# A change to a kernel

A Trainium2 kernel in Tile for eight cores. Each change is traced through the code before it is run; then its result is given, and at the end why.

## The inputs

From the reference program:

~~~python
kernel_name = 'mk_xattn_ffn_d1_seqx_r4_a0ad05'
~~~

The reference program's inputs, by name, type and shape, before any split over the cores:

~~~text
x: bfloat16 [4, 1024, 256]
ctx_1024: bfloat16 [4, 77, 256]
L0_xattn_Wq: bfloat16 [256, 256]
L0_xattn_Wkv: bfloat16 [256, 512]
L0_xattn_Wout: bfloat16 [256, 256]
L0_xattn_bout: bfloat16 [256]
L0_ffn_w_fc: bfloat16 [1024, 256]
L0_ffn_b_fc: bfloat16 [1024]
L0_ffn_w_proj: bfloat16 [256, 1024]
L0_ffn_b_proj: bfloat16 [256]
~~~

## The kernel

This version passes the check below. Parts that the changes do not touch are left out, as marked.

~~~python
import concourse.bass as bass
from concourse import mybir
F32 = mybir.dt.float32
BF = mybir.dt.bfloat16
F16 = mybir.dt.float16
I32 = mybir.dt.int32
ALU = mybir.AluOpType
ACTF = mybir.ActivationFunctionType
AX = mybir.AxisListType
N_CTX = 77
EPS = 1e-5
TINY = 2.0 ** -126
LOGIT_BOUND = 60.0
EARLY = 2
BIAS1 = {'v1': 88, 'v3': -11, 'flag': 50, 'stat3': 26, 'post2': 49, 'v00': 117, 'stat2': 32, 'vc': 37, '': 37, 'x0': 31, 'v0': 62, 'fc1': 96, 'unit': 26, 'fc0': -8, 'sq': 42, 'sums': -22, 'v2': 140, 'head1': 31, 'head3': 13, 'post1': 15, 'weights': 47, 'head2': 42, 'gelu': -6, 'post0': 44}
BIAS2 = {'sums': 40, 'ffn0': 36, 'last': 57, 'ffn2': 24, 'unit': 34, 'ffn1': 28}
NEG = -1e30
def input_shard_spec():
    batch = ("core_a", "core_b")
    every = ("core_a", "core_b", "hbm")
    return {
        "x": (batch, None, None),
        "ctx_1024": (batch, None, None),
        "L0_ffn_w_fc": (every, None),
        "L0_ffn_w_proj": (None, every),
    }
class Op:
    def __init__(self, eng, dur, fn, deps, key, alloc, free):
        self.eng, self.dur, self.fn, self.deps, self.key = eng, dur, fn, list(deps), key
        self.alloc, self.free, self.start, self.after = alloc, free, None, None
class Graph:
    SLOTS = {"m": 3, "s": 2, "o": 1, "p": 4, "pp": 2}
    LOOKAHEAD = 0.12
    def __init__(self):
        self.ops, self.tag = [], ""
    def add(self, eng, dur, fn, deps=(), key=0.0, alloc=None, free=None):
        op = Op(eng, dur, fn, [d for d in deps if d is not None], key, alloc, free)
        op.tag = self.tag
        self.ops.append(op)
        return op
    def chain(self, parts, deps, key, alloc=None):
        a = None
        for dur, fn in parts:
            a = self.add("PE", dur, fn, [*deps, a] if a is None else [a], key, alloc)
            alloc = None
        return a
    def emit_plain(self):
        for op in self.ops:
            op.fn()
    def rank(self, hints, bias):
        after = {id(op): [] for op in self.ops}
        for op in self.ops:
            for d in [*op.deps, op.after]:
                if d is not None and id(d) in after:
                    after[id(d)].append(op)
        for a, b in hints:
            after[id(a)].append(b)
        tail = {}
        def walk(op):
            if id(op) not in tail:
                tail[id(op)] = op.dur + max((walk(n) + (0.2 if n.eng != op.eng else 0.0) for n in after[id(op)]), default=0.0)
            return tail[id(op)]
        for op in self.ops:
            op.key = -walk(op) - bias.get(op.tag, 0.0)
    def emit(self, busy=None, held=None, filler=None):
# ... lines 66 to 70 left out
        todo = list(self.ops)
        own = {"ACT": 0.1, "DVE": 0.13, "POOL": 0.1}
        order = []
        while todo:
# ... lines 75 to 102 left out
        order.sort(key=lambda op: op.start)
# ... lines 104 to 115 left out
def kernel(tc, ins, outs):
# ... lines 117 to 120 left out
    GROUPS = [list(range(8))]
    vec, act, pool, pe, sync = nc.vector, nc.scalar, nc.gpsimd, nc.tensor, nc.sync
    consts = tc.tile_pool(name="consts", bufs=1)
    work = tc.tile_pool(name="work", bufs=3)
    pbuf = tc.tile_pool(name="pbuf", bufs=4)
    psS = tc.tile_pool(name="psS", bufs=2, space=bass.MemoryType.PSUM)
    psO = tc.tile_pool(name="psO", bufs=1, space=bass.MemoryType.PSUM)
    psM = tc.tile_pool(name="psM", bufs=3, space=bass.MemoryType.PSUM)
    with consts as cp, work as wp, pbuf as pp, psS as sp, psO as op_, psM as mp:
        def ctile(shape, dt, name):
            return cp.tile(shape, dt, name=name)
        def stile():
            return sp.tile([128, 2, 512], F32, name="s")
# ... lines 134 to 168 left out
        wk0 = ctile([128, 2, 16, 32], BF, "wk0")
# ... lines 170 to 175 left out
        kT = ctile([128, 4, 9 * 128], BF, "kT")
        xT = ctile([128, 2, 8 * 128], F16, "xT")
        cT = ctile([128, 2, 128], BF, "cT")
# ... lines 179 to 182 left out
        NPART = 2
        ppart = [ctile([128, 16, 128], BF, f"ppart{i}") for i in range(NPART)]
        zind = ctile([128, 92], BF, "zind")
        pm = ctile([128, 65], BF, "pm")
# ... lines 187 to 201 left out
        flag = ctile([1, 1], I32, "flag")
        pscr = [ctile([128, 8, 128], BF, f"pscr{i}") for i in range(2)]
        xTv = xT[:].rearrange("p k (t m two) -> p k t m two", t=8, two=2)
        def rstd_act(dst, var, bias):
            act.activation(dst, var, ACTF.Ln, bias=bias)
            act.activation(dst, dst, ACTF.Exp, scale=-0.5)
        def stats(t0, t1):
            st = wp.tile([128, 8, 6], F32, name="st1")
            for t in range(t0, t1):
                vec.bn_stats(st[:, t, :], xk[:, t, :])
            for t in range(t0, t1):
                vec.bn_aggr(mv1[:, t, :], st[:, t, :])
        def trans_x(ps, t):
            for k in range(2):
                for i in range(2):
                    pe.matmul(ps[:, k, 128 * i:128 * i + 128], xk[:, t + i, 128 * k:128 * k + 128], diag[:, t + i, :],
                              start=k == 0 and i == 0, stop=k == 1 and i == 1, skip_group_check=True)
        def x_evac(ps, t, k0, k1):
            vec.tensor_scalar(xT[:, k0:k1, 128 * t:128 * t + 256], ps[:, k0:k1], 60000.0, -60000.0, ALU.min, ALU.max)
        def center(ps, src):
            for k in range(2):
                for kk in range(2):
                    pe.matmul(ps[:, k, :], (Cd if k == kk else Co)[:], src(kk), start=kk == 0, stop=kk == 1)
        def mk_diag(t0, t1):
            for t in range(t0, t1):
                vec.tensor_scalar_mul(diag[:, t, :], ident[:], scl[:, t:t + 1])
        def k_evac(eng, ps, g, t):
            eng(kT[:, g:g + 2, 128 * (t + 1):128 * (t + 3)], ps)
        def q_mm(ps, c, g):
            for k in range(2):
                pe.matmul(ps, wqp[:, k, 4 * g:4 * g + 4, :], xTv[:, k, 2 * c:2 * c + 2, :, bass.ds(par_pe, 1)],
                          start=k == 0, stop=k == 1)
        def k_mm(ps, g, t):
            for k in range(2):
                pe.matmul(ps, wkp[:, k, 4 * g:4 * g + 4, :], xT[:, k, 128 * t:128 * t + 256], start=k == 0, stop=k == 1)
        def v_mm(ps, s):
            for k in range(2):
                if s == 0:
                    pe.matmul(ps, cT[:, k, :], wk_d[:, k, 256:512], start=k == 0, stop=k == 1)
                else:
                    pe.matmul(ps, xT[:, k, 128 * (s - 1):128 * s], wvc[:, k, :], start=k == 0, stop=k == 1)
        def v_evac(ps, s0, s1):
            act.copy(vaug[:, s0:s1, :, 0:16], ps.rearrange("p s (h d) -> p s h d", h=16))
        def scatter_q(c, engs):
            qv = qz[c][:].rearrange("p (g hh) q -> p g hh q", hh=4)
            for hh in range(4):
                if engs[hh]:
                    engs[hh](qv[32 * hh:32 * hh + 32, :, hh, :], qT[32 * hh:32 * hh + 32, c, :, :])
        def units(c):
            slots = {0: ["p", 1, 0], 3: ["p", 7, 0, 1, 2, 3, 4, 5, 6]}.get(c) or list(range(2 * c + 2)) + ["p"]
            if c == 0:
                slots = [1, "p", 0]
            r = []
            for s in slots:
                if s == "p":
                    r.append((c, "part", 0, 2 * c + 2))
                else:
                    r += [(c, "full", gp, s) for gp in range(2)]
            return r
        def do_s(u, ps):
            c, kind, gp, s = u
            for b in range(2):
                if kind == "full":
                    g = 2 * gp + b
                    pe.matmul(ps[:, b, :], kT[:, g, 128 * s:128 * s + 128], qz[c][:, 4 * g:4 * g + 4, :], start=True, stop=True)
                else:
                    for i in range(2):
                        g = 2 * b + i
                        pe.matmul(ps[:, b, 256 * i:256 * i + 256], kT[:, g, 128 * s:128 * s + 128],
                                  qz[c][:, 4 * g:4 * g + 4, 64:128], start=i == 0, stop=i == 1, skip_group_check=True)
        npart = [0]
        def do_exp(u, ps, pt=None):
            c, kind, gp, s = u
            if kind == "part":
                pt = ppart[npart[0] % NPART]
                npart[0] += 1
                act.activation(pt[:, :, 64:128], ps[:].rearrange("p b (h q) -> p (b h) q", h=8), ACTF.Exp, scale=0.25)
            else:
                if pt is None:
                    pt = pp.tile([128, 8, 128], BF, name="p")
                act.activation(pt[:].rearrange("p h q -> p (h q)"), ps[:].rearrange("p b n -> p (b n)"), ACTF.Exp, scale=0.25)
            return pt
        def do_mask(u, pt):
            c, kind, gp, s = u
            if kind == "part":
                vec.tensor_mul(pt[:, :, 64:128], pt[:, :, 64:128], mask[:])
            elif s == 2 * c + 1:
                vec.tensor_mul(pt[:, :, 0:64], pt[:, :, 0:64], mask[:, 0:8, :])
        def do_pv(u, pt, O, first):
            c, kind, gp, s = u
            rows = N_CTX if s == 0 else 128
            nh, h0 = (16, 0) if kind == "part" else (8, 8 * gp)
            for i in range(nh):
                pe.matmul(O[:, h0 + i, :], pt[0:rows, i, :], vaug[0:rows, s, h0 + i, :], start=first and i == 0,
                          stop=kind == "part", skip_group_check=True)
        def quant_max(src, nblk, tag):
            am = wp.tile([128, nblk], F32, name=f"{tag}_am")
            m = wp.tile([128, nblk], BF, name=f"{tag}_m")
            vec.tensor_reduce(am[:], src.rearrange("p (b i) -> p b i", i=32), AX.X, ALU.max, apply_absolute_value=True)
            vec.tensor_single_scalar(am[:].bitcast(I32), am[:].bitcast(I32), 0x7F800000, ALU.bitwise_and)
            vec.tensor_scalar(m[:], am[:], TINY, 24.0, ALU.max, ALU.mult)
            return m[:].unsqueeze(2).broadcast_to([128, nblk, 32])
        def blk(ap):
            return ap.rearrange("p (b i) -> p b i", i=32)
        def quant_free(src, dst, nblk, tag):
            m = quant_max(src, nblk, tag)
            vec.tensor_tensor(blk(dst), blk(src), m, ALU.add)
            vec.tensor_tensor(blk(dst), blk(dst), m, ALU.subtract)
        def mtile(shape, dt):
            return mp.tile(shape, dt, name="m")
        T = {}
        def put(name, tile):
            T[name] = tile
            return tile
        def b_head(G, tp, key, kl, rst, qz_ready, sc_eng):
            t, c = 2 * tp, tp
            n = f"h{tp}"
            vc, pc = vec.tensor_copy, pool.tensor_copy
            bank = "o" if tp == 1 else "m"
            dg = G.add("DVE", 0.33, lambda: mk_diag(t, t + 2), [rst], key) if tp > 1 else None
            o = G.add("PE", 0.27, lambda: trans_x(put(n + "x", (op_ if tp == 1 else mp).tile([128, 2, 256], F32, name=bank)), t),
                      [dg], key=key, alloc=bank)
            ex = G.add("DVE", 0.6, lambda: x_evac(T[n + "x"], t, 0, 2), [o], key, free=bank)
            def qmm(g):
                if g == 0:
                    put(n + "q", mtile([128, 4, 128], F32))
                for i in range(g, g + 2):
                    q_mm(T[n + "q"][:, i, :], c, i)
            qm = G.chain([(0.28, lambda g=g: qmm(g)) for g in (0, 2)], [ex], kl, "m")
            qe = G.add("DVE", 0.6, lambda: vc(qT[:, c], T[n + "q"][:]), [qm], kl, free="m")
            if sc_eng == "DVE":
                sc = [G.add("DVE", 0.8, lambda: scatter_q(c, [vc] * 4), [qe, qz_ready], kl)]
            else:
                sc = [G.add("DVE", 0.4, lambda: scatter_q(c, [vc, vc, None, None]), [qe, qz_ready], kl),
                      G.add("POOL", 1.1, lambda: scatter_q(c, [None, None, pc, pc]), [qe, qz_ready], kl)]
            ke = []
            for gp in range(2):
                def kmm(b, gp=gp):
                    if b == 0:
                        put(f"{n}k{gp}", mtile([128, 2, 256], F32))
                    k_mm(T[f"{n}k{gp}"][:, b, :], 2 * gp + b, t)
                km = G.chain([(0.27, lambda b=b, kmm=kmm: kmm(b)) for b in range(2)], [ex], kl, "m")
                ke.append(G.add("DVE", 0.6, lambda gp=gp: k_evac(vc, T[f"{n}k{gp}"][:], 2 * gp, t), [km], kl, free="m"))
            return ex, ke, sc, qe
        def b_v(G, t, key, deps):
            n = f"v{t}"
            def mm(i):
                if i == 0:
                    put(n, mtile([128, 2, 256], F32))
                v_mm(T[n][:, i, :], t + 1 + i)
            o = G.chain([(0.27, lambda i=i: mm(i)) for i in range(2)], deps, key, "m")
            return G.add("ACT", 0.48, lambda: v_evac(T[n][:], t + 1, t + 3), [o], key, free="m")
        def b_post(G, c, key, deps, okey, split=None):
            n = f"p{c}"
            halves = split or [(0, 16, deps)]
            def o1(h0, h1):
                if h0 == 0:
                    put(n + "rs", wp.tile([128, 16], F32, name="rs"))
                    put(n + "at", wp.tile([128, 16, 16], BF, name="at"))
                vec.reciprocal(T[n + "rs"][:, h0:h1], Os[c][:, h0:h1, 16])
            def o2(h0, h1):
                vec.tensor_mul(T[n + "at"][:, h0:h1], Os[c][:, h0:h1, 0:16],
                               T[n + "rs"][:, h0:h1].unsqueeze(2).broadcast_to([128, h1 - h0, 16]))
            def o3():
                tp = put(n + "t", mtile([128, 2, 128], BF))
                atf = T[n + "at"][:].rearrange("p h d -> p (h d)")
                for k in range(2):
                    pe.transpose(tp[:, k, :], atf[:, 128 * k:128 * k + 128], ident[:])
            def o4():
                vec.tensor_copy(put(n + "aT", wp.tile([128, 2, 128], BF, name="aT"))[:], T[n + "t"][:])
            def o5():
                yp = put(n + "y", mtile([128, 256], F32))
                for k in range(2):
                    pe.matmul(yp[:], T[n + "aT"][:, k, :], wo[:, k, :], start=k == 0, stop=k == 1)
            def o6():
                vec.tensor_add(put(n + "x", wp.tile([128, 256], F32, name="x1"))[:], T[n + "y"][:], xb[:, c, :])
            def o7():
                pool.tensor_add(x1b[:, c, :], T[n + "x"][:], bp_b[:])
            def o8():
                vec.bn_stats(put(n + "st", wp.tile([128, 6], F32, name="st2"))[:], T[n + "x"][:])
            def o9():
                vec.bn_aggr(put(n + "mv", wp.tile([128, 2], F32, name="mv2"))[:], T[n + "st"][:])
            def o10():
                y2 = put(n + "r", wp.tile([128, 1], F32, name="y2"))
                pool.tensor_scalar_add(y2[:], T[n + "mv"][:, 1:2], EPS)
                pool.tensor_tensor(y2[:], y2[:], half_t[:], ALU.pow)
            def o11():
                xn2 = put(n + "xn", wp.tile([128, 256], F32, name="xn2"))
                vec.tensor_scalar(xn2[:], T[n + "x"][:], T[n + "mv"][:, 0:1], T[n + "r"][:], ALU.subtract, ALU.mult)
            def o13():
                put(n + "q", wp.tile([128, 256], BF, name="t2"))
            def o14():
                tp = put(n + "u", mtile([128, 2, 128], BF))
                for k in range(2):
                    pe.transpose(tp[:, k, :], T[n + "q"][:, 128 * k:128 * k + 128], ident[:])
            def o15():
                vec.tensor_copy(xqT[:, :, 128 * c:128 * c + 128], T[n + "u"][:])
            done = []
            for h0, h1, d in halves:
                a = G.add("DVE", 0.1, lambda h0=h0, h1=h1: o1(h0, h1), d, okey)
                done.append(G.add("DVE", 0.07 + (h1 - h0) / 60, lambda h0=h0, h1=h1: o2(h0, h1), [a], okey, free="o" if h1 == 16 else None))
            B[f"free_o{c}"] = done[-1]
            a = G.add("PE", 0.14, o3, done, key, alloc="m")
            a = G.add("DVE", 0.2, o4, [a], key, free="m")
            a = G.add("PE", 0.27, o5, [a], key, alloc="m")
            a = G.add("DVE", 0.34, o6, [a, B.get(f"xb{c}")], key, free="m")
            B[f"x1b{c}"] = G.add("POOL", 0.63, o7, [a], key + 2)
            a = G.add("DVE", 0.34, o8, [a], key)
            a = G.add("DVE", 0.08, o9, [a], key)
            a = G.add("POOL", 0.7, o10, [a], key)
            a = G.add("DVE", 0.33, o11, [a], key)
            mo, a = b_quant(G, n + "z", lambda: T[n + "xn"][:], lambda: T[n + "q"][:], 8, key, [a], "DVE",
                            (lambda: pm[:, 0:64].rearrange("p (two b) -> p two b", two=2)[:, :, 0:8], lambda: pm[:, 0:8]) if split else
                            (lambda: cached([128, 8], BF, n + "zm")[:], lambda: cache[n + "zm"][:]), pre=o13, sub=not split)
            a = G.add("PE", 0.14, o14, [a], key, alloc="m")
            a = G.add("DVE", 0.2, o15, [a], key, free="m")
            return [a, b_turn(G, n + "mT", pm, pmT, 65, key, [mo], "ACT")] if split else [a]
        cache = {}
        def cached(shape, dt, name):
            if name not in cache:
                cache[name] = ctile(shape, dt, name)
            return cache[name]
        def b_quant(G, n, src, dst, nblk, key, deps, add_eng, m, pre=None, sub=False):
            w = nblk * 32
            fill, use = m
            def mb():
                return use().unsqueeze(2).broadcast_to([128, nblk, 32])
            def q1():
                if pre:
                    pre()
                vec.tensor_reduce(cached([128, nblk], F32, n + "am")[:], blk(src()), AX.X, ALU.max, apply_absolute_value=True)
            def q2():
                am = cache[n + "am"][:].bitcast(I32)
                vec.tensor_single_scalar(am, am, 0x7F800000, ALU.bitwise_and)
            def q3():
                o = fill()
                am = cache[n + "am"][:]
                if len(o.shape) == 3:
                    am = am.unsqueeze(1).broadcast_to(list(o.shape))
                vec.tensor_scalar(o, am, TINY, 24.0, ALU.max, ALU.mult)
            def q4():
                (vec if add_eng == "DVE" else pool).tensor_tensor(blk(dst()), blk(src()), mb(), ALU.add)
            a = G.add("DVE", 0.07 + w / 960, q1, deps, key)
            a = G.add("DVE", 0.08, q2, [a], key)
            b = a = G.add("DVE", 0.08, q3, [a], key)
            a = G.add(add_eng, 0.07 + w / 960 if add_eng == "DVE" else 0.05 + w / 485, q4, [a], key)
            if sub:
                a = G.add("DVE", 0.07 + w / 960, lambda: vec.tensor_tensor(blk(dst()), blk(dst()), mb(), ALU.subtract), [a], key)
            return b, a
        def b_turn(G, n, src, dst, rows, key, deps, eng="DVE"):
            def tr():
                pe.transpose(put(n, mtile([rows, 128], BF))[:], src[:], ident[:])
            o = G.add("PE", 0.1, tr, deps, key, alloc="m")
            return G.add(eng, 0.2, lambda: (vec.tensor_copy if eng == "DVE" else act.copy)(dst[:], T[n][:]), [o], key, free="m")
        def b_fc(G, c, key, deps):
            r = []
            for hf in range(2):
                def mm(i, hf=hf):
                    if i == 1:
                        put(f"f{c}{hf}", mtile([128, 512], F32))
                    fc_mm(T[f"f{c}{hf}"][:], c, hf, i, i == 1)
                def ev(hf=hf):
                    hs = slice(512 * hf, 512 * hf + 512)
                    vec.tensor_tensor(hb[:, c, hs], T[f"f{c}{hf}"][:], bfc_b[:, hs], ALU.add)
                o = G.chain([(0.27, lambda i=i, mm=mm: mm(i)) for i in (1, 2)], deps, key, "m")
                r.append(G.add("DVE", 0.6, ev, [o], key, free="m"))
            return r
        def b_weights(G, key):
            srcs = (lambda: wfc_d[:], lambda: wpj_d[:].rearrange("p a k -> p (a k)"))
            qs = []
            for i in range(2):
                qs.append(b_quant(G, f"w{i}", srcs[i], lambda i=i: T[f"wq{i}"][:], 8, key, (), "POOL",
                                  (lambda i=i: cached([128, 8], BF, f"wm{i}")[:], lambda i=i: cache[f"wm{i}"][:]),
                                  pre=lambda i=i: put(f"wq{i}", wp.tile([128, 256], BF, name=f"wq{i}")), sub=True)[1])
            def tr():
                ps = put("wt", mtile([128, 4, 128], BF))
                for k in range(2):
                    pe.transpose(ps[:, k, :], T["wq0"][:, 128 * k:128 * k + 128], ident[:])
                    pe.transpose(ps[:, 2 + k, :], T["wq1"][:, 128 * k:128 * k + 128], ident[:])
            def ev():
                vec.tensor_copy(put("wm", ctile([128, 512], BF, "wmine"))[:], T["wt"][:].rearrange("p a n -> p (a n)"))
            def comm():
                with tc.collective(replica_groups=GROUPS, shared_outs=[wT[:]], sems=1) as cc:
                    cc.remote_dma_broadcast_einops(wT[:], T["wm"][:], remote_sem=cc.sems[0], repeat="R p f -> S p R f")
                    cc.wait_inc(cc.sems[0], 16, acquire=[wT[:]])
# ... lines 487 to 490 left out
        def neg_hi(dst, ps):
            vec.tensor_scalar_mul(dst[0:64], ps, -1.0)
        def neg_lo(dst, ps):
            vec.scalar_tensor_tensor(dst[32:64], ps[32:64], -1.0, dst[32:64], ALU.mult, ALU.subtract)
        def b_sums_fc(G, key):
            for hf in range(2):
                def mm(k, hf=hf):
                    if k == 0:
                        put(f"bs{hf}", mtile([64, 512], F32))
                    pe.matmul(T[f"bs{hf}"][:], zind[:, 28 - 4 * k:92 - 4 * k], wT[:, 4 * hf:4 * hf + 4, 128 * k:128 * k + 128],
                              start=k == 0, stop=k == 1)
                sl = slice(512 * hf, 512 * hf + 512)
                a = G.chain([(0.27, lambda k=k, mm=mm: mm(k)) for k in range(2)], (), key, "m")
                a = G.add("DVE", 0.6, lambda hf=hf, sl=sl: neg_hi(Bfc[:, sl], T[f"bs{hf}"][:]), [a], key)
                B[f"Bfc{hf}"] = G.add("DVE", 0.6, lambda hf=hf, sl=sl: neg_lo(Bfc[:, sl], T[f"bs{hf}"][:]), [a], key, free="m")
        def b_sums_pj(G, key, deps):
            def mp_(r0):
                if r0 == 0:
                    put("bsp", mtile([64, 256], F32))
                for r in (r0, r0 + 1):
                    pe.matmul(T["bsp"][:], zind[:, 28 - 4 * r:92 - 4 * r], wT[:, r, 256:512], start=r == 0, stop=r == 7)
            a = G.chain([(0.27, lambda r=r: mp_(r)) for r in range(0, 8, 2)], deps, key, "m")
            a = G.add("DVE", 0.34, lambda: neg_hi(Bpj[:], T["bsp"][:]), [a], key)
            B["Bpj"] = G.add("DVE", 0.34, lambda: neg_lo(Bpj[:], T["bsp"][:]), [a], key, free="m")
        def fc_mm(ps, c, hf, i, first=False):
            if i == 0:
                pe.matmul(ps, pmT[:], Bfc[:, 512 * hf:512 * hf + 512], start=True, stop=False)
            else:
                pe.matmul(ps, xqT[:, i - 1, 128 * c:128 * c + 128], wT[:, 4 * hf:4 * hf + 4, 128 * (i - 1):128 * i],
                          start=first, stop=i == 2)
        def trans_h(ps, c, j0, j1):
            for j in range(j0, j1):
                pe.transpose(ps[:, j - j0, :], hq[:, c, 128 * j:128 * j + 128], ident[:])
        def proj_mm(ps, c, j0, j1):
            for j in range(j0, j1):
                pe.matmul(ps[:], hqT[:, c, j, :], wT[:, j, 256:512], start=False, stop=j == 7)
        def gather(c):
            with tc.collective(replica_groups=GROUPS, shared_outs=[eo[c][:]], sems=1) as cc:
                cc.remote_dma_broadcast_einops(eo[c][:], ob[:, c, :], remote_sem=cc.sems[0], repeat="R p f -> S p R f")
                cc.wait_inc(cc.sems[0], 16, acquire=[eo[c][:]])
            sync.dma_start(out=out[:, 256 * c:256 * c + 256, :].rearrange("b (p two) d -> p b two d", two=2),
                           in_=eo[c][:].rearrange("p (b two) d -> p b two d", two=2))
        def b_ffn2(G, c, key, deps, tail=False):
            tr, mos = [], []
            for hf in range(2):
# ... lines 536 to 541 left out
                o = G.add("PE", 0.27, lambda hf=hf: trans_h(put(f"t{c}{hf}", mtile([128, 4, 128], BF)), c, 4 * hf, 4 * hf + 4),
                          [q], key, alloc="m")
                def ev(j0, j1, fn, hf=hf):
                    return lambda: fn(hqT[:, c, 4 * hf + j0:4 * hf + j1], T[f"t{c}{hf}"][:, j0:j1])
                if not tail:
                    tr.append([G.add("ACT", 0.48, ev(0, 4, act.copy), [o], key, free="m") if c >= EARLY else
                               G.add("DVE", 0.34, ev(0, 4, vec.tensor_copy), [o], key, free="m")])
                else:
                    tr.append([G.add("ACT", 0.3, ev(0, 2, act.copy), [o], key),
                               G.add("DVE", 0.2, ev(2, 4, vec.tensor_copy), [o], key, free="m")])
            mo = b_turn(G, f"gmT{c}", gm[c], gmT[c], 64, key, mos, "ACT" if c >= EARLY else "DVE")
            def corr():
                pe.matmul(put(f"o{c}", mtile([128, 256], F32))[:], gmT[c][:], Bpj[:], start=True, stop=False)
            p = G.add("PE", 0.13, corr, [mo], key, alloc="m")
            p1 = p
            for j in range(0, 8, 2):
                p1 = G.add("PE", 0.27, lambda j=j: proj_mm(T[f"o{c}"], c, j, j + 2), [*tr[j // 4], p1], key)
            o = G.add("DVE", 0.34, lambda: vec.tensor_add(ob[:, c, :], T[f"o{c}"][:], x1b[:, c, :]),
                      [p1, B.get(f"x1b{c}")], key, free="m")
            o = G.add("POOL", 0.3, lambda: gather(c), [o], key)
            o = G.add("DMA", 1.5, lambda: None, [o], key)
            o = G.add(f"LINK{c}", 1.4, lambda: None, [o], key)
            o = B[f"out{c}"] = G.add("DMA", 1.6, lambda: None, [o], key)
            return o
        sqk = ctile([128, 4, 9 * 128], BF, "sqk")
        sqq = ctile([128, 4, 4, 128], BF, "sqq")
        kq = ctile([128, 32], BF, "kq")
        def b_flag(G, key, deps):
            def mm(g):
                if g == 0:
                    put("fl", mtile([128, 13, 16], F32))
                ps = T["fl"]
                for s in range(9):
                    pe.matmul(ps[:, s, 4 * g:4 * g + 4], sqk[:, g, 128 * s:128 * s + 128], ind[:],
                              start=True, stop=True, skip_group_check=True)
                for c in range(4):
                    pe.matmul(ps[:, 9 + c, 4 * g:4 * g + 4], sqq[:, c, g, :], ind[:],
                              start=True, stop=True, skip_group_check=True)
            def red():
                ps = T["fl"]
                vec.tensor_reduce(kq[:, 16:32], ps[:, 9:13, :].rearrange("p c h -> p h c"), AX.X, ALU.max)
                vec.tensor_reduce(kq[:, 0:16], ps[:, 0:9, :].rearrange("p s h -> p h s"), AX.X, ALU.max)
            def f1():
                vec.tensor_reduce(put("m32", wp.tile([32, 1], F32, name="m32"))[:], T["flt"][:], AX.X, ALU.max)
            def f2():
                vec.transpose(put("row", wp.tile([32, 32], F32, name="row"))[:], T["m32"][:].broadcast_to([32, 32]))
            def f3():
                vec.tensor_mul(put("pr", wp.tile([1, 16], F32, name="pr"))[:], T["row"][0:1, 0:16], T["row"][0:1, 16:32])
            def f4():
                vec.tensor_reduce(put("pm", wp.tile([1, 1], F32, name="pm"))[:], T["pr"][:], AX.X, ALU.max)
            def f5():
                vec.tensor_single_scalar(flag[:], T["pm"][:], 16.0 * LOGIT_BOUND * LOGIT_BOUND, ALU.is_le)
            a = None
            for g in range(4):
                a = G.add("PE", 0.34, lambda g=g: mm(g), [a, *deps], key, alloc="m" if g == 0 else None)
            a = G.add("DVE", 0.36, red, [a], key, free="m")
            a = G.add("PE", 0.1, lambda: pe.transpose(put("flt", mtile([32, 128], BF))[:], kq[:], ident[:]), [a], key, alloc="m")
            a = G.add("DVE", 0.2, f1, [a], key, free="m")
            for f in (f2, f3, f4, f5):
                a = G.add("DVE", 0.1, f, [a], key)
            return a
        seq = [u for c in range(4) for u in units(c)]
        starts = [0, 5, 14, 27, 44]
        S, Os, P, B = {}, {}, {}, {}
        def b_unit(G, i, s_deps, pv_deps, key_off=0.0, with_pv=True):
            u = seq[i]
            c, kind, gp, s = u
            if i not in S:
                def fs():
                    S[i] = stile()
                    do_s(u, S[i])
                B[f"S{i}"] = G.add("PE", 0.53, fs, s_deps, i + key_off, alloc="s")
                B[f"S{i}"].after = B.get(f"S{i - 1}")
            ptag = "pp" if kind == "part" else "p"
            e = G.add("ACT", 0.91, lambda: P.update({i: do_exp(u, S[i])}), [B.get(f"S{i}")],
                      i + key_off, alloc=ptag, free="s")
            e.after = B.get(f"E{i - 1}")
            B[f"E{i}"] = e
            if kind == "part" or s == 2 * c + 1:
                e = G.add("DVE", 0.6 if kind == "part" else 0.34, lambda: do_mask(u, P[i]), [e, B.get("mask")], i + 0.6 + key_off)
            def pv():
                if i == starts[c]:
                    Os[c] = op_.tile([128, 16, 17], F32, name="o")
                do_pv(u, P[i], Os[c], i == starts[c])
            if not with_pv:
                return None
            B[f"V{i}"] = G.add("PE", 0.4 if kind == "part" else 0.2, pv, [e, B.get(f"V{i - 1}"), *pv_deps], i + 2.3 + key_off,
                               alloc="o" if i == starts[c] else None, free=ptag)
            return B[f"V{i}"]
        act.preload_act_table_set("natural_log_exp_and_others")
        with tc.manual_schedule():
            par_pe = pe.partition_id() % 2
            vec.memset(warm[:].bitcast(F32), 0.0)
            pool.memset(ident[:], 1.0)
            pool.affine_select(out=ident[:], in_=ident[:], pattern=[[1, 128]], compare_op=ALU.is_equal,
                               fill=0.0, base=0, channel_multiplier=-1)
            vec.memset(Co[:], -1.0 / 256)
            vec.memset(eps_t[:], EPS)
            vec.memset(half_t[:], -0.5)
            pool.tensor_scalar_add(Cd[:], ident[:], -1.0 / 256)
            pool.memset(wqp[:].rearrange("p a h d -> p (a h d)").bitcast(F32), 0.0)
            pool.memset(wkp[:].rearrange("p a h d -> p (a h d)").bitcast(F32), 0.0)
            pool.memset(cT[:, :, N_CTX:128], 0.0)
            pool.memset(wk0[:].rearrange("p a h d -> p (a h d)").bitcast(F32), 0.0)
            for k in range(2):
                pool.tensor_copy(wk0[:, k, :, 0:16], wk_d[:, k, 0:256].rearrange("p (h d) -> p h d", h=16))
            vec.memset(qz[0][:].rearrange("p h q -> p (h q)").bitcast(F32), 0.0)
            wps = op_.tile([128, 512], F32, name="o")
            def warmup(n):
                for _ in range(n):
                    pe.matmul(wps[:], warm[:, 0:128], warm[:], start=True, stop=True)
            warmup(5)
            stats(0, 2)
            rstd_act(scl[:, 0:2], mv1[:, 0:2, 1], eps_t[:])
            mk_diag(0, 2)
            psA = mtile([128, 256], F32)
            for k in range(2):
                pe.matmul(psA[:], Co[:], wq_d[:, k, :], start=k == 0, stop=k == 1)
            vec.tensor_tensor(wqp[:, :, :, 0:16], wq_d[:].rearrange("p k (h d) -> p k h d", d=16),
                              psA[:].rearrange("p (h d) -> p h d", d=16).unsqueeze(1).broadcast_to([128, 2, 16, 16]), ALU.add)
            warmup(1)
            psB = mtile([128, 2, 256], F32)
            center(psB, lambda k: wk_d[:, k, 0:256])
            jk = wp.tile([128, 256], BF, name="jk")
            sm = wp.tile([128, 2], F32, name="sm")
            sq = wp.tile([128, 2], F32, name="sq")
            def sums(t):
                act.activation(jk[:], xk[:, 2 + t, :], ACTF.Identity, scale=1.0 / 256, accum_out=sm[:, t:t + 1])
                act.activation(jk[:], xk[:, 2 + t, :], ACTF.Square, scale=1.0 / 16, accum_out=sq[:, t:t + 1])
            sums(0)
            sums(1)
            vec.tensor_mul(sm[:], sm[:], sm[:])
            vec.tensor_sub(sq[:], sq[:], sm[:])
            act.copy(wkp[:, :, :, 0:16], psB[:].rearrange("p k (h d) -> p k h d", d=16))
            xps = mtile([128, 2, 256], F32)
            trans_x(xps, 0)
# ... lines 678 to 680 left out
            for k in range(2):
                pe.transpose(psC[:, k, 0:N_CTX], ctx_sb[0:N_CTX, 128 * k:128 * k + 128], ident[0:N_CTX, 0:N_CTX])
            act.copy(cT[:, :, 0:N_CTX], psC[:, :, 0:N_CTX])
            rstd_act(scl[:, 2:4], sq[:], eps_t[:])
            mk_diag(2, 4)
            qz0 = qz[0][:].rearrange("p (g hh) q -> p g hh q", hh=4)
# ... lines 687 to 689 left out
            G = Graph()
# ... lines 691 to 695 left out
            def zero_f32(ap):
                return lambda: pool.memset(ap, 0.0)
            def qz_flat(c):
                return qz[c][:].rearrange("p h q -> p (h q)").bitcast(F32)
            B["mask"] = G.add("POOL", 0.98, lambda: pool.tensor_copy(
                mask[:], mask2[:, bass.ds(par_pool, 1), :].broadcast_to([128, 16, 64])), key=-9)
            B["pp0"] = G.add("POOL", 0.46, zero_f32(ppart[0][:, :, 0:64].bitcast(F32)), key=-7)
            B["qz1"] = G.add("POOL", 0.89, zero_f32(qz_flat(1)), key=-6)
            B["ones"] = G.add("POOL", 0.64, lambda: pool.memset(vaug[:, :, :, 16:17], 1.0), key=-5)
            B["pp1"] = G.add("POOL", 0.46, zero_f32(ppart[1][:, :, 0:64].bitcast(F32)), key=-4)
            B["qz2"] = G.add("POOL", 0.89, zero_f32(qz_flat(2)), key=3)
            B["qz3"] = G.add("POOL", 0.89, zero_f32(qz_flat(3)), key=10)
            for c in range(4):
                B[f"xb{c}"] = G.add("POOL", 0.63, lambda c=c: pool.tensor_add(xb[:, c, :], xq[:, c, :], bo_b[:]), key=2 + 6 * c)
            def misc():
                pool.memset(ind[:], 1.0)
                pool.affine_select(out=ind[:], in_=ind[:], pattern=[[-32, 4]], compare_op=ALU.is_ge,
                                   fill=0.0, base=0, channel_multiplier=1)
                pool.affine_select(out=ind[:], in_=ind[:], pattern=[[32, 4]], compare_op=ALU.is_ge,
                                   fill=0.0, base=31, channel_multiplier=-1)
                pool.memset(zind[:], 0.0)
                for z in (28, 60):
                    pool.tensor_copy(zind[:, z:z + 4], ind[:])
                pool.memset(pm[:], 0.0)
                pool.memset(pm[:, 64:65], 1.0)
            B["misc"] = G.add("POOL", 1.0, misc, key=9)
            def sc0(eng, ps, gp, hhs):
                for hh in hhs:
                    r = slice(32 * hh, 32 * hh + 32)
                    eng(qz0[r, 2 * gp:2 * gp + 2, hh, :], ps[r])
            def k0mm(gp, b):
                if b == 0:
                    put(f"k0{gp}", mtile([128, 2, 256], F32))
                k_mm(T[f"k0{gp}"][:, b, :], 2 * gp + b, 0)
            def q0mm():
                ps = put("q01", mtile([128, 2, 128], F32))
                for b in range(2):
                    q_mm(ps[:, b, :], 0, 2 + b)
            ready0 = [[], []]
            o = G.add("ACT", 1.06, lambda: sc0(act.copy, psQ, 0, range(4)), [], -20, free="m")
            ready0[0].append(o)
            o = G.chain([(0.22, lambda b=b: k0mm(0, b)) for b in range(2)], [], -20, "m")
            ready0[0].append(G.add("DVE", 0.6, lambda: k_evac(vec.tensor_copy, T["k00"][:], 0, 0), [o], -20, free="m"))
            q1 = G.add("PE", 0.22, q0mm, [], -19, alloc="m")
            o = G.add("ACT", 0.53, lambda: sc0(act.copy, T["q01"], 1, (0, 1)), [q1], -19)
            ready0[1].append(G.add("DVE", 0.67, lambda: sc0(vec.tensor_copy, T["q01"], 1, (2, 3)), [o], -18, free="m"))
            o = G.chain([(0.22, lambda b=b: k0mm(1, b)) for b in range(2)], [], -18, "m")
            ready0[1].append(G.add("DVE", 0.6, lambda: k_evac(vec.tensor_copy, T["k01"][:], 2, 0), [o], -18, free="m"))
            G.tag = "vc"
            def vcen():
                center(put("vc", mtile([128, 2, 256], F32)), lambda k: wk_d[:, k, 256:512])
            o = G.add("PE", 0.53, vcen, [], 1.8, alloc="m")
            wv = G.add("ACT", 0.48, lambda: act.copy(wvc[:], T["vc"][:]), [o], 2.2, free="m")
            G.tag = "x0"
            def xk0():
                ps = put("x0", mtile([128, 4, 128], F32))
                for g in range(4):
                    for k in range(2):
                        pe.matmul(ps[:, g, :], wk0[:, k, 4 * g:4 * g + 4, :], cT[:, k, :], start=k == 0, stop=k == 1)
            o = G.add("PE", 0.53, xk0, (), 1.1, alloc="m")
            k0o = G.add("ACT", 0.48, lambda: act.copy(kT[:, :, 0:128], T["x0"][:]), [o], 1.1, free="m")
            G.tag = "v0"
            vv = {0: b_v(G, 0, 2.8, [wv, B["ones"]])}
            G.tag = "v00"
            def v00():
                v_mm(put("v00", mtile([128, 1, 256], F32))[:, 0], 0)
            o = G.add("PE", 0.27, v00, [B["ones"]], 2, alloc="m")
            v00o = G.add("ACT", 0.36, lambda: v_evac(T["v00"][:], 0, 1), [o], 3, free="m")
            heads = {}
            keys = {1: (-4, -3, 4), 2: (4, 6, 11), 3: (15, 17, 23)}
            for tp in (1, 2, 3):
                k0, k1, kv = keys[tp]
                G.tag = f"stat{tp}"
                if tp == 1:
                    rst = None
                else:
                    st = [G.add("DVE", 0.85, lambda t=2 * tp: stats(t, t + 2), (), k0)]
                    rst = G.add("ACT", 0.42, lambda t=2 * tp: rstd_act(scl[:, t:t + 2], mv1[:, t:t + 2, 1], eps_t[:]), st, k0)
                G.tag = f"head{tp}"
                heads[tp] = b_head(G, tp, k0, k1, rst, B[f"qz{tp}"], "POOL" if tp == 1 else "DVE")
                G.tag = f"v{tp}"
                vv[tp] = b_v(G, 2 * tp, kv, [wv, heads[tp][0]])
            G.tag = "sq"
            sqs = []
            for c in range(4):
                def fsq(c=c):
                    if c == 0:
                        pool.tensor_mul(sqk[:, :, 0:128], kT[:, :, 0:128], kT[:, :, 0:128])
                    pool.tensor_mul(sqk[:, :, 128 * (2 * c + 1):128 * (2 * c + 3)], kT[:, :, 128 * (2 * c + 1):128 * (2 * c + 3)],
                                    kT[:, :, 128 * (2 * c + 1):128 * (2 * c + 3)])
                sqs.append(G.add("POOL", 2.1 + (1.1 if c == 0 else 0), fsq, heads[c][1] if c else (), 24))
                if c == 0:
                    for hh in range(4):
                        r = slice(32 * hh, 32 * hh + 32)
                        sqs.append(G.add("POOL", 1.1, lambda r=r, hh=hh: pool.tensor_mul(
                            sqq[r, 0], qz0[r, :, hh, :], qz0[r, :, hh, :])))
                else:
                    sqs.append(G.add("POOL", 1.1, lambda c=c: pool.tensor_mul(sqq[:, c], qT[:, c], qT[:, c]), [heads[c][3]]))
            G.tag = "flag"
            B["flag"] = b_flag(G, 29, [*sqs, B["misc"]])
            G.tag = "weights"
            wready = b_weights(G, 6)
            FENCE = starts[3] + 9
            for i in range(FENCE):
                c, kind, gp, s = seq[i]
                sd, pd = [], [v00o if s == 0 else vv[(s - 1) // 2]]
                sd += heads[c][2] if c else ready0[gp] + (ready0[1] if kind == "part" else [])
                if s == 0:
                    sd.append(k0o)
                if s > 2:
                    h = heads[(s - 1) // 2]
                    sd += h[1] if kind == "part" else [h[1][gp]]
                if kind == "part":
                    pd.append(B[f"pp{c % 2}"])
                G.tag = "unit"
                last = b_unit(G, i, sd, pd, with_pv=i < FENCE - 2)
                if i + 1 == starts[c + 1] and c < 3:
                    G.tag = f"post{c}"
                    B[f"x{c}"] = b_post(G, c, 0, [last], 0)
                    if c < EARLY:
                        G.tag = f"fc{c}"
# ... lines 817 to 823 left out
            for c in range(3):
                hints.append((B[f"free_o{c}"], B[f"V{starts[c + 1]}"]))
            G.tag = "sums"
            b_sums_pj(G, 0, [wready, B["misc"]])
            G.tag = "gelu"
            o = G.add("ACT", 1.3, lambda: act.preload_act_table_set("gelu_and_others"), [B[f"E{FENCE - 1}"]], 100)
            for c in range(EARLY):
                o = G.add("ACT", 0.91, lambda c=c: act.activation(hb[:, c], hb[:, c], ACTF.Gelu), [o, *B[f"fc{c}"]], 100 + c)
            G.add("ACT", 1.3, lambda: act.preload_act_table_set("natural_log_exp_and_others"), [o], 110)
            G.rank(hints, BIAS1)
            G.emit(busy={"DVE": 0.2, "ACT": 0.2, "POOL": 0.2}, held={"m": 1})
        rv = nc.values_load(flag[0:1, 0:1], min_val=0, max_val=1)
        with tc.If(rv == 0):
            with tc.manual_schedule():
                W0, W1 = S[FENCE - 2], S[FENCE - 1]
                onec = wp.tile([128, 1], F32, name="onec")
                dm2 = wp.tile([128, 2, 256], BF, name="dm2")
                dm = wp.tile([128, 256], BF, name="dm")
                mpad = wp.tile([128, 4, 128], BF, name="mpad")
                vec.tensor_reduce(onec[:], ident[:].rearrange("p (a b) -> p a b", b=32)[:, :, 16], AX.X, ALU.add)
                pool.memset(dm2[:], 0.0)
                for pr in range(2):
# ... lines 846 to 850 left out
                for c in range(4):
                    mx = wp.tile([128, 16, 2], F32, name="mx")
# ... lines 853 to 869 left out
                    mm = wp.tile([128, 16], F32, name="mm")
# ... lines 871 to 879 left out
                O = Os[3]
                for c in range(4):
                    for n, u in enumerate(units(c)[:FENCE - starts[c]]):
                        W = (W0, W1)[n % 2]
# ... lines 884 to 889 left out
                    if c < 3:
                        Os[c] = O
                        H = Graph()
# ... lines 893 to 899 left out
        with tc.manual_schedule():
            G = Graph()
# ... lines 902 to 907 left out
            for i in (FENCE - 2, FENCE - 1):
                def pv(i=i):
                    do_pv(seq[i], P[i], Os[3], False)
                B[f"V{i}"] = G.add("PE", 0.2, pv, [B.get(f"V{i - 1}")], free="p")
# ... lines 912 to 924 left out
            for hf in range(2):
                def fm(hf=hf):
                    put(f"fps{hf}", stile()[:, 0, :] if hf == 0 else op_.tile([128, 512], F32, name="o")[:])
                    fc_mm(T[f"fps{hf}"], 3, hf, 0)
# ... lines 929 to 937 left out
            def filler():
                if "fill" not in T:
                    put("fill", stile())
                pe.matmul(T["fill"][:, 0, 0:256], warm[:, 0:128], warm[:, 0:256], start=True, stop=True)
# ... lines 942 to 952 left out
~~~

## The check

Each version is built for the chip and then run in the instruction-level simulator with its race detector on. The run must end, and the outputs must be finite and agree with the reference within bounds. A version can fail by a data race, a semaphore race, a deadlock, NaN or inf, wrong values, a read of memory that it has not written, or a refusal by the build. The simulator fills memory that was never written with NaN and refuses most reads of bytes that still belong to an earlier tile. Tile gives a tile its slot at its first write; tiles of one tag take their slots in the order in which the code first writes them, while other ready work may be reordered; a deadlock over slots is found when the kernel is built.

## Change 1, to the kernel above

~~~diff
--- before.py
+++ after.py
@@ -12,8 +12,8 @@
 TINY = 2.0 ** -126
 LOGIT_BOUND = 60.0
 EARLY = 2
-BIAS1 = {'v1': 88, 'v3': -11, 'flag': 50, 'stat3': 26, 'post2': 49, 'v00': 117, 'stat2': 32, 'vc': 37, '': 37, 'x0': 31, 'v0': 62, 'fc1': 96, 'unit': 26, 'fc0': -8, 'sq': 42, 'sums': -22, 'v2': 140, 'head1': 31, 'head3': 13, 'post1': 15, 'weights': 47, 'head2': 42, 'gelu': -6, 'post0': 44}
-BIAS2 = {'sums': 40, 'ffn0': 36, 'last': 57, 'ffn2': 24, 'unit': 34, 'ffn1': 28}
+BIAS1 = {'x0': -4, 'unit3': 24, 'sums': -1, 'head1k': 10, 'head3q': 4, 'fc0': 15, 'post0': 8, 'weights': -1, 'v1': 15, 'unit0': -8, 'post1': 4, 'head3': 2, 'stat3': -4, 'head2q': 15}
+BIAS2 = {'ffn1': 11, 'unit3': 56, 'unit': 355, 'ffn0': 572, 'last': 141, 'ffn2': 43, 'pv3': 39, 'sums': 6}
 NEG = -1e30
 def input_shard_spec():
     batch = ("core_a", "core_b")
@@ -327,6 +327,7 @@
                     put(n + "q", mtile([128, 4, 128], F32))
                 for i in range(g, g + 2):
                     q_mm(T[n + "q"][:, i, :], c, i)
+            G.tag = f"head{tp}q"
             qm = G.chain([(0.28, lambda g=g: qmm(g)) for g in (0, 2)], [ex], kl, "m")
             qe = G.add("DVE", 0.6, lambda: vc(qT[:, c], T[n + "q"][:]), [qm], kl, free="m")
             if sc_eng == "DVE":
@@ -335,13 +336,15 @@
                 sc = [G.add("DVE", 0.4, lambda: scatter_q(c, [vc, vc, None, None]), [qe, qz_ready], kl),
                       G.add("POOL", 1.1, lambda: scatter_q(c, [None, None, pc, pc]), [qe, qz_ready], kl)]
             ke = []
+            G.tag = f"head{tp}k"
             for gp in range(2):
                 def kmm(b, gp=gp):
                     if b == 0:
                         put(f"{n}k{gp}", mtile([128, 2, 256], F32))
                     k_mm(T[f"{n}k{gp}"][:, b, :], 2 * gp + b, t)
                 km = G.chain([(0.27, lambda b=b, kmm=kmm: kmm(b)) for b in range(2)], [ex], kl, "m")
-                ke.append(G.add("DVE", 0.6, lambda gp=gp: k_evac(vc, T[f"{n}k{gp}"][:], 2 * gp, t), [km], kl, free="m"))
+                ke.append(G.add("ACT" if tp == 1 else "DVE", 0.48 if tp == 1 else 0.6, lambda gp=gp: k_evac(
+                    act.copy if tp == 1 else vc, T[f"{n}k{gp}"][:], 2 * gp, t), [km], kl, free="m"))
             return ex, ke, sc, qe
         def b_v(G, t, key, deps):
             n = f"v{t}"
@@ -386,10 +389,29 @@
                 pool.tensor_scalar_add(y2[:], T[n + "mv"][:, 1:2], EPS)
                 pool.tensor_tensor(y2[:], y2[:], half_t[:], ALU.pow)
             def o11():
-                xn2 = put(n + "xn", wp.tile([128, 256], F32, name="xn2"))
-                vec.tensor_scalar(xn2[:], T[n + "x"][:], T[n + "mv"][:, 0:1], T[n + "r"][:], ALU.subtract, ALU.mult)
-            def o13():
-                put(n + "q", wp.tile([128, 256], BF, name="t2"))
+                xc = put(n + "xc", wp.tile([128, 256], F32, name="xc"))
+                vec.tensor_scalar_sub(xc[:], T[n + "x"][:], T[n + "mv"][:, 0:1])
+            def o12():
+                vec.tensor_reduce(cached([128, 8], F32, n + "xa")[:], blk(T[n + "xc"][:]), AX.X, ALU.max, apply_absolute_value=True)
+            def z1():
+                vec.tensor_scalar_mul(cached([128, 8], F32, n + "za")[:], cache[n + "xa"][:], T[n + "r"][:])
+            def z2():
+                am = cache[n + "za"][:].bitcast(I32)
+                vec.tensor_single_scalar(am, am, 0x7F800000, ALU.bitwise_and)
+            def z3():
+                if split:
+                    o = pm[:, 0:64].rearrange("p (two b) -> p two b", two=2)[:, :, 0:8]
+                    vec.tensor_scalar(o, cache[n + "za"][:].unsqueeze(1).broadcast_to([128, 2, 8]), TINY, 24.0, ALU.max, ALU.mult)
+                else:
+                    vec.tensor_scalar(cached([128, 8], BF, n + "zm")[:], cache[n + "za"][:], TINY, 24.0, ALU.max, ALU.mult)
+            def zm():
+                return (pm[:, 0:8] if split else cache[n + "zm"][:]).unsqueeze(2).broadcast_to([128, 8, 32])
+            def z4():
+                q = put(n + "q", wp.tile([128, 256], BF, name="t2"))
+                vec.scalar_tensor_tensor(blk(q[:]), blk(T[n + "xc"][:]), T[n + "r"][:], zm(), ALU.mult, ALU.add)
+            def z5():
+                q = T[n + "q"][:]
+                vec.tensor_tensor(blk(q), blk(q), zm(), ALU.subtract)
             def o14():
                 tp = put(n + "u", mtile([128, 2, 128], BF))
                 for k in range(2):
@@ -408,11 +430,16 @@
             B[f"x1b{c}"] = G.add("POOL", 0.63, o7, [a], key + 2)
             a = G.add("DVE", 0.34, o8, [a], key)
             a = G.add("DVE", 0.08, o9, [a], key)
-            a = G.add("POOL", 0.7, o10, [a], key)
-            a = G.add("DVE", 0.33, o11, [a], key)
-            mo, a = b_quant(G, n + "z", lambda: T[n + "xn"][:], lambda: T[n + "q"][:], 8, key, [a], "DVE",
-                            (lambda: pm[:, 0:64].rearrange("p (two b) -> p two b", two=2)[:, :, 0:8], lambda: pm[:, 0:8]) if split else
-                            (lambda: cached([128, 8], BF, n + "zm")[:], lambda: cache[n + "zm"][:]), pre=o13, sub=not split)
+            st = a
+            r = G.add("POOL", 0.7, o10, [st], key)
+            a = G.add("DVE", 0.33, o11, [st], key)
+            a = G.add("DVE", 0.34, o12, [a], key)
+            a = G.add("DVE", 0.08, z1, [a, r], key)
+            a = G.add("DVE", 0.08, z2, [a], key)
+            mo = a = G.add("DVE", 0.08, z3, [a], key)
+            a = G.add("DVE", 0.34, z4, [a], key)
+            if not split:
+                a = G.add("DVE", 0.34, z5, [a], key)
             a = G.add("PE", 0.14, o14, [a], key, alloc="m")
             a = G.add("DVE", 0.2, o15, [a], key, free="m")
             return [a, b_turn(G, n + "mT", pm, pmT, 65, key, [mo], "ACT")] if split else [a]
@@ -606,6 +633,7 @@
         def b_unit(G, i, s_deps, pv_deps, key_off=0.0, with_pv=True):
             u = seq[i]
             c, kind, gp, s = u
+            G.tag = f"unit{c}"
             if i not in S:
                 def fs():
                     S[i] = stile()
@@ -625,6 +653,7 @@
                 do_pv(u, P[i], Os[c], i == starts[c])
             if not with_pv:
                 return None
+            G.tag = f"pv{c}"
             B[f"V{i}"] = G.add("PE", 0.4 if kind == "part" else 0.2, pv, [e, B.get(f"V{i - 1}"), *pv_deps], i + 2.3 + key_off,
                                alloc="o" if i == starts[c] else None, free=ptag)
             return B[f"V{i}"]
@@ -642,6 +671,7 @@
             pool.memset(wqp[:].rearrange("p a h d -> p (a h d)").bitcast(F32), 0.0)
             pool.memset(wkp[:].rearrange("p a h d -> p (a h d)").bitcast(F32), 0.0)
             pool.memset(cT[:, :, N_CTX:128], 0.0)
+            pool.memset(kT[:, :, N_CTX:128], 0.0)
             pool.memset(wk0[:].rearrange("p a h d -> p (a h d)").bitcast(F32), 0.0)
             for k in range(2):
                 pool.tensor_copy(wk0[:, k, :, 0:16], wk_d[:, k, 0:256].rearrange("p (h d) -> p h d", h=16))
@@ -751,9 +781,9 @@
                 ps = put("x0", mtile([128, 4, 128], F32))
                 for g in range(4):
                     for k in range(2):
-                        pe.matmul(ps[:, g, :], wk0[:, k, 4 * g:4 * g + 4, :], cT[:, k, :], start=k == 0, stop=k == 1)
-            o = G.add("PE", 0.53, xk0, (), 1.1, alloc="m")
-            k0o = G.add("ACT", 0.48, lambda: act.copy(kT[:, :, 0:128], T["x0"][:]), [o], 1.1, free="m")
+                        pe.matmul(ps[:, g, 0:N_CTX], wk0[:, k, 4 * g:4 * g + 4, :], cT[:, k, 0:N_CTX], start=k == 0, stop=k == 1)
+            o = G.add("PE", 0.33, xk0, (), 1.1, alloc="m")
+            k0o = G.add("ACT", 0.31, lambda: act.copy(kT[:, :, 0:N_CTX], T["x0"][:, :, 0:N_CTX]), [o], 1.1, free="m")
             G.tag = "v0"
             vv = {0: b_v(G, 0, 2.8, [wv, B["ones"]])}
             G.tag = "v00"
@@ -783,7 +813,7 @@
                         pool.tensor_mul(sqk[:, :, 0:128], kT[:, :, 0:128], kT[:, :, 0:128])
                     pool.tensor_mul(sqk[:, :, 128 * (2 * c + 1):128 * (2 * c + 3)], kT[:, :, 128 * (2 * c + 1):128 * (2 * c + 3)],
                                     kT[:, :, 128 * (2 * c + 1):128 * (2 * c + 3)])
-                sqs.append(G.add("POOL", 2.1 + (1.1 if c == 0 else 0), fsq, heads[c][1] if c else (), 24))
+                sqs.append(G.add("POOL", 2.1 + (1.1 if c == 0 else 0), fsq, heads[c][1] if c else [k0o], 24))
                 if c == 0:
                     for hh in range(4):
                         r = slice(32 * hh, 32 * hh + 32)
~~~

### Trace

1. The hunks in order.
 - `BIAS1` and `BIAS2`: new tables that feed `rank`, so emission order changes.
 - `b_head`: tags `head{tp}q` and `head{tp}k`. For `tp == 1` the K evacuation moves from DVE to ACT: "m" tile [128,2,256] F32 into `kT`.
 - `b_post`, functions: `xn2` and `b_quant` are replaced by `o11`, `o12`, `z1` to `z5`. Tiles: `xc` (work), `xa`, `za`, `zm` (consts, [128,8]), `t2`, and `pm` when `split`.
 - `b_post`, graph: `r` (POOL) runs beside `o11` and `o12` and joins at `z1`.
 - `b_unit`: tags `unit{c}` and `pv{c}`.
 - Prelude: `pool.memset(kT[:, :, N_CTX:128], 0.0)`.
 - `xk0` and `k0o`: 77 columns instead of 128.
 - `fsq`, c = 0: deps go from `()` to `[k0o]`.

2. Bias tables. `op.key = -walk(op) - bias.get(op.tag, 0.0)` changes only a priority; an absent tag gives 0. Could a key raise an op above its producer? `emit` is partly left out, so its ready test cannot be read. `deps` is the edge list that `rank` walks, and `order.sort(key=lambda op: op.start)` sorts by modelled start. What can suffer is an edge missing from `deps`; steps 8 and 9 look for those.

3. Tags. `b_head` leaves `head{tp}k` behind, and the next line of the caller is `G.tag = f"v{tp}"`. `b_unit` leaves `pv{c}`, or `unit{c}` when `with_pv` is false. The caller then sets `post{c}`, or `unit` on the next trip, and after the loop `G.tag = "sums"`. A tag reaches nothing but `bias.get`. Closed.

4. K evacuation on ACT. `k_evac(act.copy, T["h1k0"][:], 0, 2)` writes `kT[:, 0:2, 384:640]`, shape [128,2,256], from PSUM of the same shape; the second trip writes groups 2:4. By the Trainium skill's PSUM page ScalarE may read PSUM, and the destination is SBUF bf16. The lambda binds `gp`, while `tp` is fixed for the call. `free="m"` stays on this op, so the slot model still returns the slot. Full units with s = 3 and 4 take `h[1][gp]` and the part unit at s = 4 all of `h[1]`, the same op list, and `sqs` for c = 1 takes `heads[1][1]`. The engine changed, not the edge. Closed.

5. New `b_post` operands.
 - `o11`: `xc` [128,256] F32 = `x1 - mv[:,0:1]`; all SBUF, F32 scalar, on DVE.
 - `o12`: `blk` gives [128,8,32], reduced along X into F32 [128,8].
 - `z1`: [128,8] times the [128,1] F32 `y2`. Its writer is `o10` on POOL; the edge is `[a, r]`, with `r` added before `z1`, so `emit_plain` also meets them in order.
 - `z2`: the I32 bit mask in place on `za`.
 - `z3`: split form [128,2,8] into `pm` columns 0:8 and 32:40, input `unsqueeze(1).broadcast_to([128, 2, 8])`; plain form into `zm` bf16.
 - `z4`: two SBUF tensor inputs, `xc` and the stride-0 `zm()`, plus the scalar `r`. All start at partition 0, so the different-quadrant case of the VectorE page does not arise. Argument order matches `neg_lo`: out, in0, scalar, in1, op0, op1.
 - `z5`: `t2` minus `zm`, only if not `split`.
 Is any name read before it is made? `xa` is created in `o12`, `za` in `z1`, `zm` in `z3`; each read is a later link of the one chain. `T[n + "q"]` is put in `z4`, before `z5` and `o14`. Closed.

6. Numbers. The old block maximum was max|fl((x−mu)·r)|; the new one is fl(max|xc|·r). `r` is (var+EPS)^-0.5, hence positive, and rounding is monotone, so both maxima are the same F32 value. `xc` stored as F32 equals the fp32 intermediate of the former two-op instruction. `z4` computes fl(xc·r)+m in fp32 and writes bf16, as the separate add did. Example: a maximum of 2.7 is masked to 2, m = 48, whose bf16 spacing is 0.25; the rounding step is unchanged. With `split` the offset m stays in and is corrected through `pmT`; `mo` is `z3`, the writer of `pm`, and `b_turn` depends on it. The padding columns of `pm` come from `misc`, as before. Values hold.

7. Work slots. `xc` takes 1024 B per partition in each of three buffers, exactly the removed `xn2`. The consts change is one [128,8] F32 dropped (`zam`) and two added, 32 B net per post. `mv2` and `y2` now live until `z4` at the latest. Posts 0, 1, 2 fill three slots; post 3, in the second graph, reuses post 0's, whose readers were all emitted in the first graph. In the fallback the chains run serially through `H`, and `cached` finds its names already made. No cycle.

8. `kT` columns 0:128. The memset covers 77:128 of all four groups; `k0o` covers 0:77. Together they write all 128 columns that `do_s` loads with `kT[:, g, 128 * s:128 * s + 128]` at s = 0. Bytes 154 onward start on a 2-byte boundary, as bf16 needs by the SBUF page. Formerly the padding came from zero columns of `cT`, thus zero; it still is. In `xk0` the PSUM writes are [128,77] per g, pitch 128 words, 4·512 B = one bank. Does a later g's `start` destroy an earlier g? It clears bits, not data, and each g has finished both k before the next begins. `act.copy` reads only 0:77, written by those matmuls. `v_mm` at s = 0 still reads all 128 columns of `cT`, whose tail keeps its memset. PV uses `pt[0:rows]` with rows = 77. Closed.

9. Missing edges under the new order. `fsq` at c = 0 reads `kT[:, :, 0:128]`, now after `k0o`, but also `kT[:, :, 128:384]`, written by the two k0 evacuations, which are not in its deps. The four `sqq[r, 0]` ops read `qz0` with no deps. Could either be emitted before its writer? Tails: `flag` needs about 3 after a square, so `sqk` is near 6.5 and a `sqq` near 4.3, with `sq` bias now 0 rather than 42. Ahead on POOL with longer tails are `mask` 0.98, `pp0` 0.46, `qz1` 0.89, `ones` 0.64, `pp1` 0.46, `qz2` and `qz3` 1.78, `xb0` and `xb1` 1.26: about 6.5 of modelled time, all ready at the start. The k0 evacuations and `sc0` head the longest path, taking roughly 0.22·5 + 0.6·2 on PE and DVE and 1.6 on ACT, so about 3. The margin is about 4 of modelled time. Lower `sq` bias pushes the readers later, and `k0o` is a further restraint on the larger one. The exact order rests on left-out `emit` lines, so this remains possible but not indicated.

10. Slots "o", "s", "p". `head1` uses "o" before or after `Os[0]`. If `Os[0]` came first, its release by post0 depends only on units of c = 0, which do not need `head1`; no cycle. The `.after` links keep E and S in unit order, so `npart` alternates correctly. Units FENCE−2 and FENCE−1 hold two of the four "p" slots, as before. `alloc` and `free` pairs are kept: the removed quant ops held none.

11. Weighing. No certain fault appears. Ranked doubts: an early `fsq` or `sqq` read under the new biases, a slot order that the left-out scheduler lines would decide, then a refusal of `tensor_scalar_sub`, an ordinary one-scalar vector form. The riskiest new access is the narrowed `kT` block, closed by `pool.memset(kT[:, :, N_CTX:128], 0.0)` ahead of the graph and by the `[k0o]` dep. The forecast is that the version passes.

Verdict before the run: it passes the check (chance of passing: 83 in 100).

### Result

The version passed the check.

## Why change 1 passed

A near version read memory that it had not written, or went out of bounds:

~~~text
concourse.bass_interp.WorkerFailure: Worker process crashed during simulation: 1 (exit code 1), 2 (exit code 1), 3 (exit code 1), 4 (exit code 1), 5 (exit code 1), 6 (exit code 1), 7 (exit code 1), 8 (exit code 1)
Worker 1 raised RuntimeError: Attempt to read data for sbuf tensor kT_156 (id: 34) accessed memory that's partially uninitialized
(The other workers' errors are in this exception's `raised`, and on stderr.)
~~~

From that version to this one:

~~~diff
--- before.py
+++ after.py
@@ -814,5 +814,5 @@
                     pool.tensor_mul(sqk[:, :, 128 * (2 * c + 1):128 * (2 * c + 3)], kT[:, :, 128 * (2 * c + 1):128 * (2 * c + 3)],
                                     kT[:, :, 128 * (2 * c + 1):128 * (2 * c + 3)])
-                sqs.append(G.add("POOL", 2.1 + (1.1 if c == 0 else 0), fsq, heads[c][1] if c else (), 24))
+                sqs.append(G.add("POOL", 2.1 + (1.1 if c == 0 else 0), fsq, heads[c][1] if c else [k0o], 24))
                 if c == 0:
                     for hh in range(4):
~~~

The version is most exposed at columns 0:128 of `kT`. The `x0` block used to write all 128 columns; now `k0o` writes 77 of them, with `act.copy(kT[:, :, 0:N_CTX], ...)`, and `pool.memset(kT[:, :, N_CTX:128], 0.0)` fills the other 51 in the prelude. The square of these columns, `pool.tensor_mul(sqk[:, :, 0:128], ...)`, sits in the c = 0 `fsq`, whose dependency list was `()`. Nothing in the graph then kept it behind `k0o`.

The near version differs only in that list, and its run stopped with a read of `kT_156` that is "partially uninitialized". That fits a read of 0:128 with the memset's columns present and the 77 missing. The message names the tensor, not the instruction, but every other printed reader of `kT` is kept behind its writers by `deps` or by the `.after` chain, so by the printed code `fsq` is the reader; columns 128:384 are not excluded by the message alone. Adding `[k0o]` cured it.

The rule comes from code and message together: a `Graph` op is placed by its key and its `deps`, so a read absent from `deps` may be emitted before its writer, and Tile then has no earlier write to wait for. The new bias tables changed those keys. The reads of `kT[:, :, 128:384]` and of `qz0` still have no edge. In this order the `kT` read came late enough, since an unwritten one is refused; for `qz0` the pass does not show it, because the prelude's `vec.memset(qz[0]...)` makes an early read return zeros without a refusal.

On a chip. No chip run of this version is shown, and a pass in the simulator leaves that open.

The trace in hindsight. The forecast was right. Steps 8 and 9 decided it: the memset plus `k0o` cover the columns, and `[k0o]` orders the square. Step 9 called `[k0o]` only "a further restraint on the larger one"; the near version shows it was the needed one for that order. Its "margin is about 4 of modelled time" was measured against the k0 evacuations and `sc0`, not against `k0o`, so it was no safeguard for columns 0:77: without the edge the square did come too early. Step 2's "an edge missing from `deps`" was the right suspicion. The result settles the open doubts on `kT[:, :, 128:384]` and slot order for this emission order only; it does not settle `qz0`, where an early read of zeros need not change the flag or the outputs, and the missing edges remain. Steps 2 and 9 rested on left-out `emit` lines.

To carry over. When a change retunes the priorities of a list-scheduled graph or narrows a write, list for each reader every region it reads and check that each writer is kept ahead of it by `deps`, directly or through other ops, or by the `.after` chain, rather than estimating that it will run late enough.
